# A change to a kernel

A Trainium2 kernel in raw Bass. Each change is traced through the code before it is run; then its result is given, and at the end why.

## The inputs

From the reference program:

~~~python
kernel_name = 'mk_adaln_ffn_d2_seqx_r8_d4e09d'
~~~

The reference program's inputs, by name, type and shape:

~~~text
x: float32 [4, 256, 256]
cond_2048: float32 [4, 256]
L0_cond_W_ih: float32 [256, 768]
L0_cond_W_hh: float32 [256, 768]
L0_cond_b_ih: float32 [768]
L0_cond_b_hh: float32 [768]
L0_ffn_router_w: float32 [256, 8]
L0_ffn_gate_up_w: float32 [8, 256, 256]
L0_ffn_down_w: float32 [8, 128, 256]
L0_ffn_shared_gate_w: float32 [256, 128]
L0_ffn_shared_up_w: float32 [256, 128]
L0_ffn_shared_down_w: float32 [128, 256]
L1_cond_b: float32 [256]
L1_ffn_router_w: float32 [8, 256]
L1_ffn_down_w: float32 [8, 16, 256]
L1_ffn_up_w: float32 [8, 256, 16]
~~~

## The kernel

This version passes the check below. Parts that the changes do not touch are left out, as marked.

~~~python
from contextlib import ExitStack
import concourse.bass as bass
from concourse import mybir
F32 = mybir.dt.float32
ALU = mybir.AluOpType
ACT = mybir.ActivationFunctionType
AX = mybir.AxisListType
P = 128
B = 4
D = 256
T = 256
HALVES = D // P
STEPS = P // B
CHUNKS = T // STEPS
G3 = 3 * D
HB = HALVES * B
QUADS = 4
QF = P // QUADS
BLOCK = HALVES * QF
E0, I0 = 8, 128
E1, I1 = 8, 16
UNITS = E0 + 1
TAPS = 4
CARRY = (TAPS - 1) * B
def build(nc, x_c, small_d, bias_d, w_ih_d, w_hh_d, r0_d, gu_d, dn_d, sg_d, su_d, sd_d, r1_d, d1_d, u1_d, out_c):
    with ExitStack() as ctx:
        def sb(name, shape, dt=F32):
            return ctx.enter_context(nc.sbuf_tensor(name, shape, dt))
        def bank(name, shape):
            return ctx.enter_context(nc.psum_tensor(name, shape, F32))
        def sem(name):
            return ctx.enter_context(nc.semaphore(name))
        w_ih = sb("w_ih", [P, HALVES, G3])
        w_hh = sb("w_hh", [P, HALVES, G3])
        gate_up = sb("gate_up", [P, UNITS, HALVES, 2 * I0])
        down = sb("down", [P, UNITS, D])
        router0 = sb("router0", [P, HALVES, E0])
        proj1 = sb("proj1", [P, HALVES, E1 * I1 + E1])
        up1 = sb("up1", [P, D])
        ident = sb("ident", [P, P])
# ... lines 41 to 48 left out
        before = sb("before", [P, E0, E0])
# ... lines 50 to 59 left out
        hist = sb("hist", [P, HALVES, P])
        moe0_x = sb("moe0_x", [P, HALVES, P])
# ... lines 62 to 66 left out
        pairs = sb("pairs", [P, E0, 2, E0])
        rank = sb("rank", [P, E0])
        probs = sb("probs", [P, E0])
        sig_gate = sb("sig_gate", [P, I0])
        act_gate = sb("act_gate", [P, I0])
        hidden0 = sb("hidden0", [P, I0])
        hidden0_c = sb("hidden0_c", [P, P])
        y = sb("y", [P, HALVES, P])
        hx1 = sb("hx1", [P, E1 * I1 + E1])
        top1 = sb("top1", [P, 1])
        neg_top1 = sb("neg_top1", [P, 1])
        sig_up = sb("sig_up", [P, E1])
        sig_dn = sb("sig_dn", [P, E1])
        expd = sb("expd", [P, E1])
        total = sb("total", [P, 1])
        weights = sb("weights", [P, E1])
        gate1 = sb("gate1", [P, E1])
        sig_hx = sb("sig_hx", [P, E1 * I1])
        act1 = sb("act1", [P, E1 * I1])
        gated1 = sb("gated1", [P, E1 * I1])
        gated1_c = sb("gated1_c", [P, P])
        out_sb = sb("out_sb", [P, HALVES, P])
        ps_r = bank("ps_r", [P, 512])
        ps_hn = bank("ps_hn", [P, 512])
        ps_z = bank("ps_z", [P, 512])
        ps_gi = bank("ps_gi", [P, 512])
        ps_gu = bank("ps_gu", [P, 512])
        ps_t = bank("ps_t", [P, 512])
# ... lines 95 to 117 left out
        hist_kept = sem("hist_kept")
# ... lines 119 to 124 left out
        moe0_x_ready = sem("moe0_x_ready")
        logits0_summed = sem("logits0_summed")
        logits0_ready = sem("logits0_ready")
# ... lines 128 to 132 left out
        hidden0_ready = sem("hidden0_ready")
        hidden0_turned = sem("hidden0_turned")
        hidden0_c_ready = sem("hidden0_c_ready")
# ... lines 136 to 139 left out
        hx1_ready = sem("hx1_ready")
        top1_ready = sem("top1_ready")
        exp_ready = sem("exp_ready")
        soft_step = sem("soft_step")
        sig_hx_ready = sem("sig_hx_ready")
        act1_ready = sem("act1_ready")
        gated1_ready = sem("gated1_ready")
        gated1_turned = sem("gated1_turned")
        gated1_c_ready = sem("gated1_c_ready")
        moe1_summed = sem("moe1_summed")
        out_ready = sem("out_ready")
        carried = sem("carried")
        WARM_UPS = 6
        SMALL_LOADS, MOE_LOADS = 2, 9
        CLEARS, BIASES, POOL_CONSTS = 10, 2 + HALVES, 5
        CONV_OPS = HALVES * TAPS
        RANK_OPS = 4
        SOFT_OPS = 9
        def gate_cols(w, k, gate, quad):
            cols = w[:, k, gate * D:(gate + 1) * D] if k is not None else w[:, gate * D:(gate + 1) * D]
            return cols.rearrange("p (c q f) -> p c q f", c=HALVES, q=QUADS)[:, :, quad, :]
        def gate_out(ps, quad):
            return ps[QF * quad:QF * quad + B, 0:BLOCK].rearrange("p (c f) -> p c f", c=HALVES)
        def slot(buf, slots, i):
            return buf.rearrange("p (b c n) -> p c b n", c=HALVES, n=slots)[:, :, :, i]
        def hid_cols(i, k=None):
            h = slot(hid[i % 2][:, 2:2 + 3 * HB], 3, 0)
            return h if k is None else h[:, k, :]
        def turned_slot(buf, slots, i):
            return buf.rearrange("p (f c n) -> p c f n", c=HALVES, n=slots)[:, :, :, i]
        def halves_of(block):
            return block.rearrange("p (c f) -> p c f", c=HALVES)
        def step_slots(i, half):
            steps = cand_in[:, 0:STEPS * 4 * HB].rearrange("p (s b c n) -> p s b c n", s=STEPS, b=B, c=HALVES)
            return steps[:, :, :, half, i]
        def runs_after(n, least):
            return not isinstance(n, int) or n >= least
        FIRST_LOOP, LAST_LOOP = 2, CHUNKS - 2
        def iterations(eng, run):
            run(0, gru=True, pre=True, moe0=False, moe1=False)
            run(1, gru=True, pre=True, moe0=True, moe1=False)
            with eng.Fori(FIRST_LOOP, LAST_LOOP + 1) as c:
                run(c, gru=True, pre=True, moe0=True, moe1=True)
            run(CHUNKS - 1, gru=True, pre=False, moe0=True, moe1=True)
            run(CHUNKS, gru=False, pre=False, moe0=True, moe1=True)
            run(CHUNKS + 1, gru=False, pre=False, moe0=False, moe1=True)
        TAIL_STEPS = STEPS + 1
        def turn_at(gru):
            return 3 if gru else 4
        def down_at(gru):
            return 5 if gru else 8
        def gu_bank(u, gru):
            return ps_gu if gru or u % 2 == 0 else ps_z
        def unit_of(s, at):
            u, rest = divmod(s - at, 3)
            return u if rest == 0 and 0 <= u < UNITS else None
        block = ctx.enter_context(nc.Block())
        @block.sync
        def _(sp):
# ... lines 199 to 202 left out
            sp.dma_start(w_hh[:, :, :], w_hh_d).then_inc(loaded_gru, 16)
            sp.dma_start(gate_up[:, 1:UNITS, :, :], gu_d).then_inc(loaded_moe, 16)
            sp.dma_start(down[:, 1:UNITS, :], dn_d).then_inc(loaded_moe, 16)
            sp.dma_start(router0[:, :, :], r0_d).then_inc(loaded_moe, 16)
            sp.dma_start(gate_up[:, 0, :, 0:I0], sg_d).then_inc(loaded_moe, 16)
            sp.dma_start(gate_up[:, 0, :, I0:2 * I0], su_d).then_inc(loaded_moe, 16)
            sp.dma_start(down[:, 0, :], sd_d).then_inc(loaded_moe, 16)
            sp.dma_start(proj1[:, :, 0:E1 * I1], d1_d).then_inc(loaded_moe, 16)
            sp.dma_start(proj1[:, :, E1 * I1:E1 * I1 + E1], r1_d).then_inc(loaded_moe, 16)
            sp.dma_start(up1[:, :], u1_d).then_inc(loaded_moe, 16)
            def run(c, gru, pre, moe0, moe1):
                if pre:
                    sp.wait_ge(in_summed, c + 1)
                    sp.dma_start(x_pre[:, :, :], x_c[c + 1].rearrange("p (c t) -> p c t", c=HALVES))\
                      .then_inc(x_pre_loaded, 16)
                if moe0:
                    if runs_after(c, 2):
                        sp.wait_ge(x1_ready, c - 1)
                    sp.dma_start(x_res[:, :, :], x_c[c - 1].rearrange("p (c t) -> p c t", c=HALVES))\
                      .then_inc(x_res_loaded, 16)
                if moe1:
                    sp.wait_ge(out_ready, c - 1)
                    sp.dma_start(out_c[c - 2].rearrange("p (c t) -> p c t", c=HALVES), out_sb[:, :, :])\
                      .then_inc(stored, 16)
            iterations(sp, run)
            sp.wait_ge(stored, 16 * CHUNKS)
        @block.gpsimd
        def _(pool):
            nc.gpsimd.memset(ident[:, :], 0.0).then_inc(pool_const, 1)
            nc.gpsimd.memset(before[:, :, :], 1.0).then_inc(pool_const, 1)
            nc.gpsimd.memset(ones[:, :, :], 1.0).then_inc(pool_const, 1)
            pool.wait_ge(pool_const, 3)
            nc.gpsimd.affine_select(out=ident[:, :], in_=ident[:, :], compare_op=ALU.not_equal, fill=1.0, base=0,
                                    pattern=[[-1, P]], channel_multiplier=1).then_inc(pool_const, 1)
            nc.gpsimd.affine_select(out=before[:, :, :], in_=before[:, :, :], compare_op=ALU.is_gt, fill=0.0, base=0,
                                    pattern=[[1, E0], [-1, E0]], channel_multiplier=0).then_inc(pool_const, 1)
            def run(c, gru, pre, moe0, moe1):
                if not gru:
                    return
                for s in range(STEPS):
                    pool.wait_ge(h_ready, STEPS * c + s + 2)
                    nc.gpsimd.tensor_tensor(hist[:, :, B * s:B * s + B], hid_cols(s + 1), ones[:, :, 0:B], ALU.mult)\
                      .then_inc(hist_kept, 1)
                if runs_after(c, 1):
                    pool.wait_ge(gu_summed, UNITS * c)
                pool.wait_ge(hist_kept, STEPS * (c + 1))
                nc.gpsimd.tensor_tensor(moe0_x[:, :, :], hist[:, :, :], ones[:, :, :], ALU.mult)\
                  .then_inc(moe0_x_ready, 1)
                pool.wait_ge(moe0_x_ready, c + 1)
            iterations(pool, run)
        @block.scalar
        def _(act):
            def copy_gi_z(q):
                act.wait_ge(gi_summed, q + 1)
                if runs_after(q, 1):
                    act.wait_ge(gi_used, q)
                nc.scalar.activation(gi_z[:, :], ps_gi[:, 0:D], ACT.Copy).then_inc(gi_z_ready, 1)
            def place_gi_r(q):
                for half in range(HALVES):
                    nc.scalar.activation(
                        gi_r[:, half, :, :],
                        ps_gi[:, D + half * P:D + (half + 1) * P].rearrange("p (s b) -> p s b", b=B),
                        ACT.Identity, bias=r_bias[:, half:half + 1]).then_inc(gi_r_ready, 1)
            def place_in(q):
                act.wait_ge(in_summed, q + 1)
                for half in range(HALVES):
                    nc.scalar.activation(step_slots(2, half),
                                         ps_moe1[:, half * P:(half + 1) * P].rearrange("p (s b) -> p s b", b=B),
                                         ACT.Identity, bias=b_in[:, half:half + 1]).then_inc(in_ready, 1)
# ... lines 272 to 276 left out
            def gru_step(c, s):
                n = STEPS * c + s
                act.wait_ge(r_arg_ready, n + 1)
                nc.scalar.activation(slot(cand_mul[:, :], 4, 2), r_arg[:, :, :], ACT.Sigmoid).then_inc(cand_parts, 1)
                act.wait_ge(z_summed, n + 1)
                nc.scalar.activation(z_rows[:, :], ps_z[:, 0:BLOCK], ACT.Sigmoid).then_inc(z_rows_ready, 1)
                act.wait_ge(arg_ready, n + 1)
                four_in = cand_out[:, :].rearrange("p (j four) -> p j four", four=4)[:, :, 2:4]
                trip_out = hid[s % 2][:, 2:2 + 3 * HB].rearrange("p (j three) -> p j three", three=3)[:, :, 1:3]
                nc.scalar.activation(trip_out, four_in, ACT.Tanh, scale=-1.0).then_inc(upd_parts, 1)
            def run(c, gru, pre, moe0, moe1):
                for s in range(STEPS if gru else TAIL_STEPS):
                    if gru:
                        gru_step(c, s)
                    if moe0:
                        q = c - 1
                        if s == 2:
                            act.wait_ge(logits0_ready, q + 1)
                            nc.scalar.activation(sig0[:, :], logits0[:, :], ACT.Sigmoid).then_inc(sig0_ready, 1)
                        u = unit_of(s, 1)
                        if u is not None:
                            n = UNITS * q + u
                            act.wait_ge(gu_summed, n + 1)
                            if u == 0:
                                if runs_after(q, 1):
                                    act.wait_ge(hidden0_ready, n)
                                nc.scalar.activation(sig_gate[:, :], gu_bank(u, gru)[:, 0:I0], ACT.Sigmoid)\
                                  .then_inc(sig_gate_ready, 1)
                            else:
                                act.wait_ge(hidden0_ready, n)
                                if u == 1:
                                    act.wait_ge(rank0_step, RANK_OPS * (q + 1))
                                nc.scalar.activation(sig_gate[:, :], gu_bank(u, gru)[:, 0:I0], ACT.Sigmoid,
                                                     scale=probs[:, u - 1:u]).then_inc(sig_gate_ready, 1)
                        u = unit_of(s, turn_at(gru))
                        if u is not None:
                            n = UNITS * q + u
                            act.wait_ge(hidden0_turned, n + 1)
                            if runs_after(n, 1):
                                act.wait_ge(down_summed, n)
                            nc.scalar.activation(hidden0_c[:, :], ps_t[:, 0:P], ACT.Copy).then_inc(hidden0_c_ready, 1)
                    if moe1:
                        q = c - 2
                        if s == 11:
                            act.wait_ge(top1_ready, 2 * (q + 1))
                            nc.scalar.activation(sig_up[:, :], hx1[:, E1 * I1:E1 * I1 + E1], ACT.Sigmoid,
                                                 bias=neg_top1[:, 0:1]).then_inc(exp_ready, 1)
                            nc.scalar.activation(sig_dn[:, :], hx1[:, E1 * I1:E1 * I1 + E1], ACT.Sigmoid,
                                                 bias=top1[:, 0:1], scale=-1.0).then_inc(exp_ready, 1)
                            nc.scalar.activation(sig_hx[:, :], hx1[:, 0:E1 * I1], ACT.Sigmoid).then_inc(sig_hx_ready, 1)
                        if s == 19:
                            act.wait_ge(gated1_turned, q + 1)
                            nc.scalar.activation(gated1_c[:, :], ps_moe1[:, D:D + P], ACT.Copy).then_inc(gated1_c_ready, 1)
                    if pre:
                        if s == STEPS - 2:
                            copy_gi_z(c + 1)
                        if s == STEPS - 1:
                            place_gi_r(c + 1)
                            place_in(c + 1)
            iterations(act, run)
        @block.vector
        def _(dve):
# ... lines 339 to 343 left out
            nc.vector.tensor_tensor(z_bias[:, :], z_bias_rows[:, 0, :], z_bias_rows[:, 1, :], ALU.add)\
              .then_inc(biases_ready, 1)
            nc.vector.tensor_tensor(r_bias[:, :], b_ir, b_hr, ALU.add).then_inc(biases_ready, 1)
            dve.wait_ge(cleared, CLEARS)
            nc.vector.memset(slot(cand_mul[:, :], 4, 1), 1.0).then_inc(masks_ready, 1)
# ... lines 349 to 357 left out
            def turn_rh(c, n, s):
                dve.wait_ge(r_summed, n + 1)
                nc.vector.transpose(turned_r[:, :], ps_r[:, 0:BLOCK]).then_inc(r_turned, 1)
                if s == 0:
                    dve.wait_ge(gi_r_ready, HALVES * (c + 1))
# ... lines 363 to 366 left out
                nc.vector.transpose(turned_slot(cand_in[:, 4 * HB * s:4 * HB * s + 4 * BLOCK], 4, 1),
                                    halves_of(ps_hn[:, 0:BLOCK])).then_inc(cand_parts, 1)
            def candidate(c, n, s):
                dve.wait_ge(cand_parts, 2 * (n + 1))
                if s == 0:
                    dve.wait_ge(in_ready, HALVES * (c + 1))
                nc.vector.tensor_tensor_scan(cand_out[:, :], cand_mul[:, :], cand_in[:, 4 * HB * s:4 * HB * (s + 1)],
                                             0.0, ALU.mult, ALU.add).then_inc(arg_ready, 1)
            def turn_z(n):
                dve.wait_ge(z_rows_ready, n + 1)
                nc.vector.transpose(turned_slot(upd_mul[:, :], 3, 2), halves_of(z_rows[:, :])).then_inc(upd_parts, 1)
            def update(n, s):
                dve.wait_ge(upd_parts, 2 * (n + 1))
                if runs_after(n, 2):
                    dve.wait_ge(hist_kept, n - 1)
                nc.vector.tensor_tensor_scan(hid[(s + 1) % 2][:, 0:3 * HB], upd_mul[:, 0:3 * HB],
                                             hid[s % 2][:, 2:2 + 3 * HB], 0.0, ALU.mult, ALU.add).then_inc(h_ready, 1)
            def compare(values, which, op):
                at_j = values[:, None, :].to_broadcast([P, E0, E0])
                at_e = values[:, :, None].to_broadcast([P, E0, E0])
                return nc.vector.tensor_tensor(pairs[:, :, which, :], at_j, at_e, op)
            def unit_hidden(q, u, ps_gu):
                n = UNITS * q + u
                dve.wait_ge(sig_gate_ready, n + 1)
                if u == 0:
                    nc.vector.tensor_tensor(act_gate[:, :], ps_gu[:, 0:I0], sig_gate[:, :], ALU.mult)\
                      .then_inc(act_gate_ready, 1)
                else:
                    nc.vector.scalar_tensor_tensor(act_gate[:, :], ps_gu[:, 0:I0], probs[:, u - 1:u], sig_gate[:, :],
                                                   ALU.mult, ALU.mult).then_inc(act_gate_ready, 1)
                dve.wait_ge(act_gate_ready, n + 1)
                if runs_after(n, 1):
                    dve.wait_ge(hidden0_turned, n)
                if u == 0:
                    nc.vector.tensor_tensor(hidden0[:, :], ps_gu[:, I0:2 * I0], act_gate[:, :], ALU.mult)\
                      .then_inc(hidden0_ready, 1)
                else:
                    nc.vector.scalar_tensor_tensor(hidden0[:, :], ps_gu[:, I0:2 * I0], probs[:, u - 1:u],
                                                   act_gate[:, :], ALU.mult, ALU.mult).then_inc(hidden0_ready, 1)
            def moe0_part(q, s, gru):
                if s == 2:
                    dve.wait_ge(logits0_summed, q + 1)
                    nc.vector.tensor_copy(logits0[:, :], ps_t[:, 0:E0]).then_inc(logits0_ready, 1)
                if s == 3:
                    dve.wait_ge(logits0_ready, q + 1)
                    compare(logits0, 0, ALU.is_gt)
                    compare(logits0, 1, ALU.is_equal).then_inc(rank0_step, 1)
                    dve.wait_ge(rank0_step, RANK_OPS * q + 1)
                    nc.vector.tensor_tensor(pairs[:, :, 1, :], pairs[:, :, 1, :], before[:, :, :], ALU.mult)\
                      .then_inc(rank0_step, 1)
                if s == 4:
                    dve.wait_ge(rank0_step, RANK_OPS * q + 2)
                    nc.vector.tensor_reduce(rank[:, :], pairs[:, :, :, :], AX.XY, ALU.add).then_inc(rank0_step, 1)
                    dve.wait_ge(rank0_step, RANK_OPS * q + 3)
                    dve.wait_ge(sig0_ready, q + 1)
                    nc.vector.scalar_tensor_tensor(probs[:, :], rank[:, :], 1.5, sig0[:, :], ALU.is_lt, ALU.mult)\
                      .then_inc(rank0_step, 1)
                u = unit_of(s, 2)
                if u is not None:
                    unit_hidden(q, u, gu_bank(u, gru))
                if s == (STEPS - 2 if gru else TAIL_STEPS - 1):
                    dve.wait_ge(down_summed, UNITS * (q + 1))
                    dve.wait_ge(x_res_loaded, 16 * (q + 1))
                    if runs_after(q, 1):
                        dve.wait_ge(carried, q)
                    nc.vector.tensor_tensor(x1[:, :, CARRY:CARRY + P],
                                            ps_moe0[:, 0:D].rearrange("p (c t) -> p c t", c=HALVES), x_res[:, :, :],
                                            ALU.add).then_inc(x1_ready, 1)
            def conv(q, tap):
                for half in range(HALVES):
                    src = x1[:, half, B * tap:B * tap + P]
                    w = cond[:, half, tap:tap + 1]
                    if tap == 0:
                        if runs_after(q, 1):
                            dve.wait_ge(proj1_summed, q)
                        nc.vector.tensor_scalar(y[:, half, :], src, w, conv_b[:, half:half + 1], ALU.mult, ALU.add)\
                          .then_inc(conv_step, 1)
                    else:
                        dve.wait_ge(conv_step, CONV_OPS * q + HALVES * (tap - 1) + half + 1)
                        nc.vector.scalar_tensor_tensor(y[:, half, :], src, w, y[:, half, :], ALU.mult, ALU.add)\
                          .then_inc(conv_step, 1)
            def soft_before(q, k):
                dve.wait_ge(soft_step, SOFT_OPS * q + k - 1)
            def moe1_part(q, s):
                if s == 0:
                    dve.wait_ge(x1_ready, q + 1)
                if s in (0, 1, 6, 7):
                    conv(q, (0, 1, 6, 7).index(s))
                if s == 10:
                    dve.wait_ge(proj1_summed, q + 1)
                    nc.vector.tensor_copy(hx1[:, :], ps_moe1[:, 0:E1 * I1 + E1]).then_inc(hx1_ready, 1)
                    dve.wait_ge(hx1_ready, q + 1)
                    nc.vector.tensor_reduce(top1[:, :], hx1[:, E1 * I1:E1 * I1 + E1], AX.X, ALU.max)\
                      .then_inc(top1_ready, 1)
                    dve.wait_ge(top1_ready, 2 * q + 1)
                    nc.vector.tensor_scalar(neg_top1[:, :], top1[:, :], -1.0, None, ALU.mult).then_inc(top1_ready, 1)
                if s == 12:
                    dve.wait_ge(exp_ready, 2 * (q + 1))
                    nc.vector.reciprocal(sig_dn[:, :], sig_dn[:, :]).then_inc(soft_step, 1)
                    soft_before(q, 2)
                    nc.vector.tensor_tensor(expd[:, :], sig_up[:, :], sig_dn[:, :], ALU.mult).then_inc(soft_step, 1)
                    soft_before(q, 3)
                    nc.vector.tensor_reduce(total[:, :], expd[:, :], AX.X, ALU.add).then_inc(soft_step, 1)
                if s == 13:
                    soft_before(q, 4)
                    nc.vector.reciprocal(total[:, :], total[:, :]).then_inc(soft_step, 1)
                    soft_before(q, 5)
                    nc.vector.tensor_scalar(weights[:, :], expd[:, :], total[:, 0:1], None, ALU.mult)\
                      .then_inc(soft_step, 1)
                if s == 15:
                    soft_before(q, 6)
                    compare(weights, 0, ALU.is_gt)
                    compare(weights, 1, ALU.is_equal).then_inc(soft_step, 1)
                    soft_before(q, 7)
                    nc.vector.tensor_tensor(pairs[:, :, 1, :], pairs[:, :, 1, :], before[:, :, :], ALU.mult)\
                      .then_inc(soft_step, 1)
                if s == 16:
                    soft_before(q, 8)
                    nc.vector.tensor_reduce(rank[:, :], pairs[:, :, :, :], AX.XY, ALU.add).then_inc(soft_step, 1)
                    soft_before(q, 9)
                    nc.vector.scalar_tensor_tensor(gate1[:, :], rank[:, :], 1.5, weights[:, :], ALU.is_lt, ALU.mult)\
                      .then_inc(soft_step, 1)
                if s == 18:
                    dve.wait_ge(sig_hx_ready, q + 1)
                    nc.vector.tensor_tensor(act1[:, :], hx1[:, 0:E1 * I1], sig_hx[:, :], ALU.mult)\
                      .then_inc(act1_ready, 1)
                    dve.wait_ge(act1_ready, q + 1)
                    dve.wait_ge(soft_step, SOFT_OPS * (q + 1))
                    nc.vector.tensor_tensor(gated1[:, :].rearrange("p (e i) -> p e i", e=E1),
                                            act1[:, :].rearrange("p (e i) -> p e i", e=E1),
                                            gate1[:, :, None].to_broadcast([P, E1, I1]), ALU.mult)\
                      .then_inc(gated1_ready, 1)
                if s == 24:
                    dve.wait_ge(moe1_summed, q + 1)
                    if runs_after(q, 1):
                        dve.wait_ge(stored, 16 * q)
                    nc.vector.tensor_tensor(out_sb[:, :, :], ps_moe1[:, 0:D].rearrange("p (c t) -> p c t", c=HALVES),
                                            x1[:, :, CARRY:CARRY + P], ALU.add).then_inc(out_ready, 1)
                if s == 25:
                    nc.vector.tensor_copy(x1[:, :, 0:CARRY], x1[:, :, P:P + CARRY]).then_inc(carried, 1)
            def run(c, gru, pre, moe0, moe1):
                for s in range(STEPS if gru else TAIL_STEPS):
                    if gru:
                        n = STEPS * c + s
                        turn_rh(c, n, s)
                        candidate(c, n, s)
                        turn_z(n)
                        update(n, s)
                    if moe0:
                        moe0_part(c - 1, s, gru)
                    if moe1:
                        moe1_part(c - 2, s)
            iterations(dve, run)
        @block.tensor
        def _(pe):
            def input_z(q, s):
                n = STEPS * q + s
                if s == 0:
                    pe.wait_ge(gi_z_ready, q + 1)
                if runs_after(n, 1):
                    pe.wait_ge(z_rows_ready, n)
                for quad in range(QUADS):
                    last = nc.tensor.matmul(gate_out(ps_z, quad), ident[:, B * s:B * s + B],
                                            gate_cols(gi_z, None, 0, quad), start=True, stop=False,
                                            skip_group_check=True)
                if s == STEPS - 1:
                    last.then_inc(gi_used, 1)
            def gru_step(c, s):
                n = STEPS * c + s
                pe.wait_ge(h_ready, n + 1)
                for ps, gate, summed in ((ps_r, 0, r_summed), (ps_hn, 2, hn_summed), (ps_z, 1, z_summed)):
                    for k in range(HALVES):
                        for quad in range(QUADS):
                            last = nc.tensor.matmul(gate_out(ps, quad), hid_cols(s, k), gate_cols(w_hh, k, gate, quad),
                                                    start=(gate != 1 and k == 0), stop=(k == HALVES - 1),
                                                    skip_group_check=True)
                    last.then_inc(summed, 1)
            COLS = D // P
            PRE_PARTS = COLS + HALVES * COLS + HALVES * HALVES
            def pre_rz(q, j):
                if j == 0:
                    if runs_after(q, 1):
                        pe.wait_ge(gi_z_ready, q)
                        pe.wait_ge(gi_r_ready, HALVES * q)
                if j == COLS:
                    pe.wait_ge(x_pre_loaded, 16 * (q + 1))
                k, col = j // COLS - 1, j % COLS
                if k < 0:
                    nc.tensor.matmul(ps_gi[:, P * col:P * (col + 1)], ones[0:1, 0, :], z_bias[0:1, P * col:P * (col + 1)],
                                     start=(col == 0), stop=False, skip_group_check=True)
                elif k < HALVES:
                    nc.tensor.matmul(ps_gi[:, P * col:P * (col + 1)], x_pre[:, k, :],
                                     w_ih[:, k, D + P * col:D + P * (col + 1)], start=False, stop=(k == HALVES - 1),
                                     skip_group_check=True)
                else:
                    half, k = divmod(j - COLS - HALVES * COLS, HALVES)
                    last = nc.tensor.matmul(ps_gi[:, D + half * P:D + (half + 1) * P],
                                            w_ih[:, k, half * P:(half + 1) * P], x_pre[:, k, :], start=False,
                                            stop=(k == HALVES - 1), skip_group_check=True)
                if j == PRE_PARTS - 1:
                    last.then_inc(gi_summed, 1)
            def pre_in(q, j, moe1_done):
                half, k = j // HALVES, j % HALVES
                if j == 0:
                    if runs_after(q, 1):
                        pe.wait_ge(in_ready, HALVES * q)
                    if moe1_done is not None:
                        pe.wait_ge(out_ready, moe1_done)
                last = nc.tensor.matmul(ps_moe1[:, half * P:(half + 1) * P],
                                        w_ih[:, k, 2 * D + half * P:2 * D + (half + 1) * P], x_pre[:, k, :],
                                        start=(j == 0), stop=(k == HALVES - 1), skip_group_check=True)
                if j == 2 * HALVES - 1:
                    last.then_inc(in_summed, 1)
            def moe0_part(q, s, gru):
                u = unit_of(s, 0)
                if u is not None:
                    n = UNITS * q + u
                    if u == 0:
                        pe.wait_ge(moe0_x_ready, q + 1)
                    if gru and runs_after(n, 1):
                        pe.wait_ge(hidden0_ready, n)
                    elif not gru:
                        pe.wait_ge(hidden0_ready, n - 1)
                    nc.tensor.matmul(gu_bank(u, gru)[:, 0:2 * I0], moe0_x[:, 0, :], gate_up[:, u, 0, :], start=True, stop=False)
                u = unit_of(s, 1)
                if u is not None:
                    last = nc.tensor.matmul(gu_bank(u, gru)[:, 0:2 * I0], moe0_x[:, 1, :], gate_up[:, u, 1, :], start=False,
                                            stop=True)
                    last.then_inc(gu_summed, 1)
                if s == 2:
                    if runs_after(q, 1):
                        pe.wait_ge(hidden0_c_ready, UNITS * q)
                    for k in range(HALVES):
                        last = nc.tensor.matmul(ps_t[:, 0:E0], moe0_x[:, k, :], router0[:, k, :], start=(k == 0),
                                                stop=(k == HALVES - 1))
                    last.then_inc(logits0_summed, 1)
                u = unit_of(s, turn_at(gru))
                if u is not None:
                    n = UNITS * q + u
                    pe.wait_ge(hidden0_ready, n + 1)
                    if u == 0:
                        pe.wait_ge(logits0_ready, q + 1)
                    else:
                        pe.wait_ge(hidden0_c_ready, n)
                    nc.tensor.transpose(ps_t[:, 0:P], hidden0[:, :], ident[:, :]).then_inc(hidden0_turned, 1)
                u = unit_of(s, down_at(gru))
                if u is not None:
                    n = UNITS * q + u
                    pe.wait_ge(hidden0_c_ready, n + 1)
                    if u == 0 and runs_after(q, 1):
                        pe.wait_ge(x1_ready, q)
                    for half in range(HALVES):
                        last = nc.tensor.matmul(ps_moe0[:, half * P:(half + 1) * P],
                                                down[:, u, half * P:(half + 1) * P], hidden0_c[:, :],
                                                start=(u == 0 and half == 0), stop=(u == UNITS - 1),
                                                skip_group_check=True)
                    last.then_inc(down_summed, 1)
            def moe1_part(q, s):
                if s in (8, 10):
                    k = (8, 10).index(s)
                    if k == 0:
                        pe.wait_ge(conv_step, CONV_OPS * (q + 1))
                        placed = min(q + 3, CHUNKS) if isinstance(q, int) else q + 3
                        pe.wait_ge(in_ready, HALVES * placed)
                        if runs_after(q, 1):
                            pe.wait_ge(out_ready, q)
                    last = nc.tensor.matmul(ps_moe1[:, 0:E1 * I1 + E1], y[:, k, :], proj1[:, k, :], start=(k == 0),
                                            stop=(k == HALVES - 1))
                    if k == HALVES - 1:
                        last.then_inc(proj1_summed, 1)
                if s == 19:
                    pe.wait_ge(gated1_ready, q + 1)
                    pe.wait_ge(hx1_ready, q + 1)
                    nc.tensor.transpose(ps_moe1[:, D:D + P], gated1[:, :], ident[:, :]).then_inc(gated1_turned, 1)
                if s in (20, 22):
                    half = (20, 22).index(s)
                    if half == 0:
                        pe.wait_ge(gated1_c_ready, q + 1)
                    last = nc.tensor.matmul(ps_moe1[:, half * P:(half + 1) * P], up1[:, half * P:(half + 1) * P],
                                            gated1_c[:, :], start=(half == 0), stop=True, skip_group_check=True)
                    if half == HALVES - 1:
                        last.then_inc(moe1_summed, 1)
            RZ_AT = (1, 2, 4, 5, 7, 11, 13, 14, 16, 17)
            IN_AT = (27, 27, 28, 28)
            def pre_part(q, s, moe1_done):
                for j, at in enumerate(RZ_AT):
                    if at == s:
                        pre_rz(q, j)
                for j, at in enumerate(IN_AT):
                    if at == s:
                        pre_in(q, j, moe1_done)
            def keep_warm():
                nc.tensor.matmul(ps_gu[:, 0:D], ident[:, :], ones[:, :, :], start=True, stop=True)
            def run(c, gru, pre, moe0, moe1):
                if isinstance(c, int) and c == 1:
                    pe.wait_ge(loaded_moe, 16 * MOE_LOADS)
                for s in range(STEPS if gru else TAIL_STEPS):
                    if gru:
                        gru_step(c, s)
                    if moe0:
                        moe0_part(c - 1, s, gru)
                    if moe1:
                        moe1_part(c - 2, s)
                    if pre:
                        pre_part(c + 1, s, c - 1 if moe1 else None)
                    if gru and not moe0 and s not in IN_AT:
                        keep_warm()
                    if gru and s < STEPS - 1:
                        input_z(c, s + 1)
                    elif pre:
                        input_z(c + 1, 0)
            pe.wait_ge(pool_const, POOL_CONSTS)
            for _ in range(WARM_UPS):
                keep_warm()
            pe.wait_ge(biases_ready, BIASES)
            pe.wait_ge(cleared, CLEARS)
            pe.wait_ge(loaded_in, 16)
            for j in range(PRE_PARTS):
                pre_rz(0, j)
            for j in range(2 * HALVES):
                pre_in(0, j, None)
            input_z(0, 0)
            pe.wait_ge(loaded_gru, 16)
            iterations(pe, run)
def kernel(x, cond_2048, L0_cond_W_ih, L0_cond_W_hh, L0_cond_b_ih, L0_cond_b_hh, L0_ffn_router_w, L0_ffn_gate_up_w,
# ... lines 692 to 696 left out
    def halves(w):
        w = np.asarray(w)
        return w.reshape((HALVES, P) + w.shape[1:]).swapaxes(0, 1)
# ... lines 700 to 720 left out
    args = [nc.dram_tensor(name, a.shape, mybir.dt.from_np(a.dtype), kind="ExternalInput").ap()
            for name, a in arrays.items()]
    out = nc.dram_tensor("out_c", (CHUNKS, P, D), F32, kind="ExternalOutput").ap()
# ... lines 724 to 727 left out
~~~

## The check

Each version is built for the chip and then run in the instruction-level simulator with its race detector on. The run must end, and the outputs must be finite and agree with the reference within bounds. A version can fail by a data race, a semaphore race, a deadlock, NaN or inf, wrong values, a read of memory that it has not written, or a refusal by the build. The simulator fills memory that was never written with NaN and refuses most reads of bytes that still belong to an earlier tile.

## Change 1, to the kernel above

~~~diff
--- before.py
+++ after.py
@@ -79,7 +79,7 @@
         sig_dn = sb("sig_dn", [P, E1])
         expd = sb("expd", [P, E1])
         total = sb("total", [P, 1])
-        weights = sb("weights", [P, E1])
+        chosen = sb("chosen", [P, E1])
         gate1 = sb("gate1", [P, E1])
         sig_hx = sb("sig_hx", [P, E1 * I1])
         act1 = sb("act1", [P, E1 * I1])
@@ -140,6 +140,7 @@
         hx1_ready = sem("hx1_ready")
         top1_ready = sem("top1_ready")
         exp_ready = sem("exp_ready")
+        rank1_step = sem("rank1_step")
         soft_step = sem("soft_step")
         sig_hx_ready = sem("sig_hx_ready")
         act1_ready = sem("act1_ready")
@@ -149,12 +150,14 @@
         moe1_summed = sem("moe1_summed")
         out_ready = sem("out_ready")
         carried = sem("carried")
-        WARM_UPS = 6
+        WARM_UPS = 5
         SMALL_LOADS, MOE_LOADS = 2, 9
         CLEARS, BIASES, POOL_CONSTS = 10, 2 + HALVES, 5
         CONV_OPS = HALVES * TAPS
+        TAIL_BANKS = 4
         RANK_OPS = 4
-        SOFT_OPS = 9
+        RANK1_OPS = 3
+        SOFT_OPS = 6
         def gate_cols(w, k, gate, quad):
             cols = w[:, k, gate * D:(gate + 1) * D] if k is not None else w[:, gate * D:(gate + 1) * D]
             return cols.rearrange("p (c q f) -> p c q f", c=HALVES, q=QUADS)[:, :, quad, :]
@@ -183,13 +186,15 @@
             run(CHUNKS - 1, gru=True, pre=False, moe0=True, moe1=True)
             run(CHUNKS, gru=False, pre=False, moe0=True, moe1=True)
             run(CHUNKS + 1, gru=False, pre=False, moe0=False, moe1=True)
-        TAIL_STEPS = STEPS + 1
         def turn_at(gru):
-            return 3 if gru else 4
+            return 3 if gru else 8
         def down_at(gru):
-            return 5 if gru else 8
+            return 5 if gru else 11
+        TAIL_STEPS = 3 * (UNITS - 1) + down_at(False) + 1
         def gu_bank(u, gru):
-            return ps_gu if gru or u % 2 == 0 else ps_z
+            return ps_gu if gru else (ps_gu, ps_z, ps_r, ps_hn)[u % TAIL_BANKS]
+        def rank0_at(gru):
+            return 2 if gru else 1
         def unit_of(s, at):
             u, rest = divmod(s - at, 3)
             return u if rest == 0 and 0 <= u < UNITS else None
@@ -243,6 +248,8 @@
                     pool.wait_ge(h_ready, STEPS * c + s + 2)
                     nc.gpsimd.tensor_tensor(hist[:, :, B * s:B * s + B], hid_cols(s + 1), ones[:, :, 0:B], ALU.mult)\
                       .then_inc(hist_kept, 1)
+                if isinstance(c, int) and c == CHUNKS - 1:
+                    return
                 if runs_after(c, 1):
                     pool.wait_ge(gu_summed, UNITS * c)
                 pool.wait_ge(hist_kept, STEPS * (c + 1))
@@ -290,7 +297,7 @@
                         gru_step(c, s)
                     if moe0:
                         q = c - 1
-                        if s == 2:
+                        if s == rank0_at(gru):
                             act.wait_ge(logits0_ready, q + 1)
                             nc.scalar.activation(sig0[:, :], logits0[:, :], ACT.Sigmoid).then_inc(sig0_ready, 1)
                         u = unit_of(s, 1)
@@ -317,7 +324,7 @@
                             nc.scalar.activation(hidden0_c[:, :], ps_t[:, 0:P], ACT.Copy).then_inc(hidden0_c_ready, 1)
                     if moe1:
                         q = c - 2
-                        if s == 11:
+                        if s == 13:
                             act.wait_ge(top1_ready, 2 * (q + 1))
                             nc.scalar.activation(sig_up[:, :], hx1[:, E1 * I1:E1 * I1 + E1], ACT.Sigmoid,
                                                  bias=neg_top1[:, 0:1]).then_inc(exp_ready, 1)
@@ -404,17 +411,17 @@
                     nc.vector.scalar_tensor_tensor(hidden0[:, :], ps_gu[:, I0:2 * I0], probs[:, u - 1:u],
                                                    act_gate[:, :], ALU.mult, ALU.mult).then_inc(hidden0_ready, 1)
             def moe0_part(q, s, gru):
-                if s == 2:
+                if s == rank0_at(gru):
                     dve.wait_ge(logits0_summed, q + 1)
                     nc.vector.tensor_copy(logits0[:, :], ps_t[:, 0:E0]).then_inc(logits0_ready, 1)
-                if s == 3:
+                if s == rank0_at(gru) + 1:
                     dve.wait_ge(logits0_ready, q + 1)
                     compare(logits0, 0, ALU.is_gt)
                     compare(logits0, 1, ALU.is_equal).then_inc(rank0_step, 1)
                     dve.wait_ge(rank0_step, RANK_OPS * q + 1)
                     nc.vector.tensor_tensor(pairs[:, :, 1, :], pairs[:, :, 1, :], before[:, :, :], ALU.mult)\
                       .then_inc(rank0_step, 1)
-                if s == 4:
+                if s == rank0_at(gru) + 2:
                     dve.wait_ge(rank0_step, RANK_OPS * q + 2)
                     nc.vector.tensor_reduce(rank[:, :], pairs[:, :, :, :], AX.XY, ALU.add).then_inc(rank0_step, 1)
                     dve.wait_ge(rank0_step, RANK_OPS * q + 3)
@@ -445,51 +452,47 @@
                         dve.wait_ge(conv_step, CONV_OPS * q + HALVES * (tap - 1) + half + 1)
                         nc.vector.scalar_tensor_tensor(y[:, half, :], src, w, y[:, half, :], ALU.mult, ALU.add)\
                           .then_inc(conv_step, 1)
-            def soft_before(q, k):
-                dve.wait_ge(soft_step, SOFT_OPS * q + k - 1)
             def moe1_part(q, s):
                 if s == 0:
                     dve.wait_ge(x1_ready, q + 1)
                 if s in (0, 1, 6, 7):
                     conv(q, (0, 1, 6, 7).index(s))
-                if s == 10:
+                logits = hx1[:, E1 * I1:E1 * I1 + E1]
+                if s == 12:
                     dve.wait_ge(proj1_summed, q + 1)
                     nc.vector.tensor_copy(hx1[:, :], ps_moe1[:, 0:E1 * I1 + E1]).then_inc(hx1_ready, 1)
                     dve.wait_ge(hx1_ready, q + 1)
-                    nc.vector.tensor_reduce(top1[:, :], hx1[:, E1 * I1:E1 * I1 + E1], AX.X, ALU.max)\
-                      .then_inc(top1_ready, 1)
+                    nc.vector.tensor_reduce(top1[:, :], logits, AX.X, ALU.max).then_inc(top1_ready, 1)
+                    compare(logits, 0, ALU.is_gt)
                     dve.wait_ge(top1_ready, 2 * q + 1)
                     nc.vector.tensor_scalar(neg_top1[:, :], top1[:, :], -1.0, None, ALU.mult).then_inc(top1_ready, 1)
-                if s == 12:
+                if s == 13:
+                    compare(logits, 1, ALU.is_equal).then_inc(rank1_step, 1)
+                    dve.wait_ge(rank1_step, RANK1_OPS * q + 1)
+                    nc.vector.tensor_tensor(pairs[:, :, 1, :], pairs[:, :, 1, :], before[:, :, :], ALU.mult)\
+                      .then_inc(rank1_step, 1)
+                    dve.wait_ge(rank1_step, RANK1_OPS * q + 2)
+                    nc.vector.tensor_reduce(rank[:, :], pairs[:, :, :, :], AX.XY, ALU.add).then_inc(rank1_step, 1)
+                if s == 15:
                     dve.wait_ge(exp_ready, 2 * (q + 1))
                     nc.vector.reciprocal(sig_dn[:, :], sig_dn[:, :]).then_inc(soft_step, 1)
-                    soft_before(q, 2)
+                    dve.wait_ge(soft_step, SOFT_OPS * q + 1)
                     nc.vector.tensor_tensor(expd[:, :], sig_up[:, :], sig_dn[:, :], ALU.mult).then_inc(soft_step, 1)
-                    soft_before(q, 3)
+                    dve.wait_ge(soft_step, SOFT_OPS * q + 2)
                     nc.vector.tensor_reduce(total[:, :], expd[:, :], AX.X, ALU.add).then_inc(soft_step, 1)
-                if s == 13:
-                    soft_before(q, 4)
-                    nc.vector.reciprocal(total[:, :], total[:, :]).then_inc(soft_step, 1)
-                    soft_before(q, 5)
-                    nc.vector.tensor_scalar(weights[:, :], expd[:, :], total[:, 0:1], None, ALU.mult)\
-                      .then_inc(soft_step, 1)
-                if s == 15:
-                    soft_before(q, 6)
-                    compare(weights, 0, ALU.is_gt)
-                    compare(weights, 1, ALU.is_equal).then_inc(soft_step, 1)
-                    soft_before(q, 7)
-                    nc.vector.tensor_tensor(pairs[:, :, 1, :], pairs[:, :, 1, :], before[:, :, :], ALU.mult)\
+                    dve.wait_ge(rank1_step, RANK1_OPS * (q + 1))
+                    nc.vector.scalar_tensor_tensor(chosen[:, :], rank[:, :], 1.5, expd[:, :], ALU.is_lt, ALU.mult)\
                       .then_inc(soft_step, 1)
                 if s == 16:
-                    soft_before(q, 8)
-                    nc.vector.tensor_reduce(rank[:, :], pairs[:, :, :, :], AX.XY, ALU.add).then_inc(soft_step, 1)
-                    soft_before(q, 9)
-                    nc.vector.scalar_tensor_tensor(gate1[:, :], rank[:, :], 1.5, weights[:, :], ALU.is_lt, ALU.mult)\
-                      .then_inc(soft_step, 1)
-                if s == 18:
+                    dve.wait_ge(soft_step, SOFT_OPS * q + 3)
+                    nc.vector.reciprocal(total[:, :], total[:, :]).then_inc(soft_step, 1)
                     dve.wait_ge(sig_hx_ready, q + 1)
                     nc.vector.tensor_tensor(act1[:, :], hx1[:, 0:E1 * I1], sig_hx[:, :], ALU.mult)\
                       .then_inc(act1_ready, 1)
+                    dve.wait_ge(soft_step, SOFT_OPS * q + 5)
+                    nc.vector.tensor_scalar(gate1[:, :], chosen[:, :], total[:, 0:1], None, ALU.mult)\
+                      .then_inc(soft_step, 1)
+                if s == 18:
                     dve.wait_ge(act1_ready, q + 1)
                     dve.wait_ge(soft_step, SOFT_OPS * (q + 1))
                     nc.vector.tensor_tensor(gated1[:, :].rearrange("p (e i) -> p e i", e=E1),
@@ -577,38 +580,34 @@
                                         start=(j == 0), stop=(k == HALVES - 1), skip_group_check=True)
                 if j == 2 * HALVES - 1:
                     last.then_inc(in_summed, 1)
+            def moe0_logits(q, x):
+                if runs_after(q, 1):
+                    pe.wait_ge(hidden0_c_ready, UNITS * q)
+                for k in range(HALVES):
+                    last = nc.tensor.matmul(ps_t[:, 0:E0], x[:, k, :], router0[:, k, :], start=(k == 0),
+                                            stop=(k == HALVES - 1))
+                last.then_inc(logits0_summed, 1)
             def moe0_part(q, s, gru):
+                x = moe0_x if gru else hist
+                if s == 0 and gru:
+                    pe.wait_ge(moe0_x_ready, q + 1)
+                elif s == 0:
+                    pe.wait_ge(hist_kept, T)
+                    moe0_logits(q, x)
                 u = unit_of(s, 0)
                 if u is not None:
-                    n = UNITS * q + u
-                    if u == 0:
-                        pe.wait_ge(moe0_x_ready, q + 1)
-                    if gru and runs_after(n, 1):
+                    n = UNITS * q + u - (0 if gru else TAIL_BANKS - 1)
+                    if runs_after(n, 1):
                         pe.wait_ge(hidden0_ready, n)
-                    elif not gru:
-                        pe.wait_ge(hidden0_ready, n - 1)
-                    nc.tensor.matmul(gu_bank(u, gru)[:, 0:2 * I0], moe0_x[:, 0, :], gate_up[:, u, 0, :], start=True, stop=False)
+                    nc.tensor.matmul(gu_bank(u, gru)[:, 0:2 * I0], x[:, 0, :], gate_up[:, u, 0, :], start=True,
+                                     stop=False)
                 u = unit_of(s, 1)
                 if u is not None:
-                    last = nc.tensor.matmul(gu_bank(u, gru)[:, 0:2 * I0], moe0_x[:, 1, :], gate_up[:, u, 1, :], start=False,
-                                            stop=True)
+                    last = nc.tensor.matmul(gu_bank(u, gru)[:, 0:2 * I0], x[:, 1, :], gate_up[:, u, 1, :],
+                                            start=False, stop=True)
                     last.then_inc(gu_summed, 1)
-                if s == 2:
-                    if runs_after(q, 1):
-                        pe.wait_ge(hidden0_c_ready, UNITS * q)
-                    for k in range(HALVES):
-                        last = nc.tensor.matmul(ps_t[:, 0:E0], moe0_x[:, k, :], router0[:, k, :], start=(k == 0),
-                                                stop=(k == HALVES - 1))
-                    last.then_inc(logits0_summed, 1)
-                u = unit_of(s, turn_at(gru))
-                if u is not None:
-                    n = UNITS * q + u
-                    pe.wait_ge(hidden0_ready, n + 1)
-                    if u == 0:
-                        pe.wait_ge(logits0_ready, q + 1)
-                    else:
-                        pe.wait_ge(hidden0_c_ready, n)
-                    nc.tensor.transpose(ps_t[:, 0:P], hidden0[:, :], ident[:, :]).then_inc(hidden0_turned, 1)
+                if s == 2 and gru:
+                    moe0_logits(q, x)
                 u = unit_of(s, down_at(gru))
                 if u is not None:
                     n = UNITS * q + u
@@ -621,6 +620,15 @@
                                                 start=(u == 0 and half == 0), stop=(u == UNITS - 1),
                                                 skip_group_check=True)
                     last.then_inc(down_summed, 1)
+                u = unit_of(s, turn_at(gru))
+                if u is not None:
+                    n = UNITS * q + u
+                    pe.wait_ge(hidden0_ready, n + 1)
+                    if u == 0:
+                        pe.wait_ge(logits0_ready, q + 1)
+                    else:
+                        pe.wait_ge(hidden0_c_ready, n)
+                    nc.tensor.transpose(ps_t[:, 0:P], hidden0[:, :], ident[:, :]).then_inc(hidden0_turned, 1)
             def moe1_part(q, s):
                 if s in (8, 10):
                     k = (8, 10).index(s)
@@ -655,6 +663,7 @@
                 for j, at in enumerate(IN_AT):
                     if at == s:
                         pre_in(q, j, moe1_done)
+            LONE_WARM_UPS = {7: 5, 18: 7}
             def keep_warm():
                 nc.tensor.matmul(ps_gu[:, 0:D], ident[:, :], ones[:, :, :], start=True, stop=True)
             def run(c, gru, pre, moe0, moe1):
@@ -669,8 +678,11 @@
                         moe1_part(c - 2, s)
                     if pre:
                         pre_part(c + 1, s, c - 1 if moe1 else None)
-                    if gru and not moe0 and s not in IN_AT:
+                    if gru and s not in IN_AT and (s > IN_AT[-1] or not moe0):
                         keep_warm()
+                    if not moe0 and not gru and s in LONE_WARM_UPS:
+                        for _ in range(LONE_WARM_UPS[s]):
+                            keep_warm()
                     if gru and s < STEPS - 1:
                         input_z(c, s + 1)
                     elif pre:
@@ -680,8 +692,10 @@
                 keep_warm()
             pe.wait_ge(biases_ready, BIASES)
             pe.wait_ge(cleared, CLEARS)
+            for j in range(COLS):
+                pre_rz(0, j)
             pe.wait_ge(loaded_in, 16)
-            for j in range(PRE_PARTS):
+            for j in range(COLS, PRE_PARTS):
                 pre_rz(0, j)
             for j in range(2 * HALVES):
                 pre_in(0, j, None)
~~~

### Trace

1. The hunks, in order.
 - SBUF: `weights` becomes `chosen`, [P, E1].
 - New semaphore `rank1_step`.
 - Constants: `WARM_UPS` 5, `TAIL_BANKS` 4, `RANK1_OPS` 3, `SOFT_OPS` 6.
 - Tail schedule (`gru=False`): `turn_at` 4 to 8, `down_at` 8 to 11, `TAIL_STEPS` = 3*8 + 11 + 1 = 36. `gu_bank` rotates ps_gu, ps_z, ps_r, ps_hn. `rank0_at` is 2, or 1 in the tail.
 - Pool: in run 7 it returns before writing `moe0_x`.
 - ACT: sig0 at `rank0_at`; the router sigmoids move from s = 11 to 13.
 - DVE moe0: the ranking follows `rank0_at`.
 - DVE moe1: ranking now on logits, at s = 12, 13, 15, 16; `soft_before` is removed.
 - PE moe0: `moe0_logits` split out, `hist` read in the tail, down placed before turn.
 - PE: extra `keep_warm` calls into ps_gu, and `LONE_WARM_UPS`.
 - PE startup: the bias part of `pre_rz` runs before `loaded_in`.

2. `chosen` and the counts. `soft_step` per chunk: reciprocal 1, expd 2, total 3, chosen 4, reciprocal of total 5, gate1 6; this equals `SOFT_OPS`. `gate1` waits for `SOFT_OPS * q + 5`, which covers both `chosen` and `total`. `rank1_step` per chunk: compare 1, mask 2, reduce 3; this equals `RANK1_OPS`. Before `chosen`, the wait is `RANK1_OPS * (q + 1)`, and the expd it reads is covered by the earlier wait for 2 steps. All the increments come from DVE. The counts agree.

3. Does the early `compare(logits, 0, ...)`, which has no increment, lose its order? It writes `pairs[:, :, 0, :]` after `hx1_ready`. The reduce at s = 13 waits for two later DVE instructions, and the Trainium skill calls the VectorE queue strict FIFO. The earlier reader of `pairs` in the runs with moe0, the moe0 reduce at s = 4 (s = 3 in the tail), was waited on through `rank0_step` before `probs`; in run CHUNKS + 1 it is the moe1 reduce of run CHUNKS, waited on through `rank1_step` before `chosen`. No conflict appears.

4. `hist` in the tail. Pool increments `hist_kept` 32 times in each of 8 runs, 256 = T, and PE waits `pe.wait_ge(hist_kept, T)`. Pool writes nothing afterwards. `moe0_x_ready` reaches 7 (c = 0..6), and the gru runs need at most q + 1 = 7 at c = 7. This closes with the wait on T.

5. Are ps_z, ps_r and ps_hn free for tail units 1, 2 and 3? `hist_kept` = 256 follows the last `h_ready`, hence the last `update`, which waited on `upd_parts` and so on the sigmoid and transpose chain. No `input_z` follows s = 31 of run 7, as `pre` is False. Part of `turn_rh` is left out, but its printed reads of ps_r and ps_hn precede that update on DVE. Reuse: unit 4 returns to ps_gu and waits for `hidden0_ready` >= 63 + 4 - 3 = 64, which is unit 0 finished. That is the right value.

6. The extra `keep_warm` at s = 29..31 with moe0: ps_gu's last reader is the hidden product of unit 8. PE's transpose of unit 8 at s = 3 + 24 = 27 waited for that `hidden0_ready`. At s = 7 and 18 of the last run, the transpose at s = 32 of the run before did the same. Both are ordered.

7. Startup: `pre_rz(0, j)` for j < COLS = 2 has k = -1 and reads only `ones` and `z_bias`. `pool_const` and `biases_ready` precede it. Fine.

8. Tail with later turns: can the engines still meet? Run c = CHUNKS = 8 has moe0 with q = 7 and moe1 with q = 6. On DVE, unit u is at s = 2 + 3u:
 `if runs_after(n, 1): dve.wait_ge(hidden0_turned, n)`
 with n = 63 + u, so the transpose of unit u - 1 must be done. PE does that transpose at s = 8 + 3(u - 1) = 5 + 3u. DVE thus sits at step 2 + 3u until PE gets through the turn of step 5 + 3u. PE must need nothing in between that DVE makes at or after 2 + 3u.

9. First trips, moe0 alone.
 - u = 0: DVE s = 2 needs 63 turns, present from chunk 6.
 - u = 1: DVE s = 5 needs turn 64, PE s = 8, which waits for `hidden0_ready` >= 64, made at DVE s = 2. Fine.
 - u = 2: DVE s = 8 needs turn 65, PE s = 11. Down of unit 0 comes first there and waits for `hidden0_c_ready` >= 64, which ACT makes at s = 8, after its sigmoid for u = 2 at s = 7 (needs `hidden0_ready` 65, DVE s = 5). Fine.
 So moe0 alone makes progress.

10. Now moe1 between them. PE s = 8 does its turn of unit 0 in `moe0_part`, then waits for `conv_step`; DVE, freed at s = 5, finishes conv at s = 7. Fine. PE s = 10 waits for nothing new. DVE s = 12 reads the projection PE finished at s = 10. Fine.

11. The next PE wait in moe1:
 `if s == 19: pe.wait_ge(gated1_ready, q + 1)`
 With q = 6 this needs 7. Its seventh increment comes from DVE's `if s == 18:` block in this same run. Before s = 18, DVE passes s = 17: `unit_of(17, 2)` gives divmod(15, 3) = (5, 0), so unit 5, n = 68, and DVE waits `hidden0_turned` >= 68, i.e. unit 4's transpose. PE issues that at s = 8 + 12 = 20.

12. Could PE reach 20 otherwise? At s = 17 it turns unit 3 (count 67). At s = 18 and 19 it issues unit 6's matmuls, with a wait for `hidden0_ready` >= 63 + 6 - 3 = 66, met. Then at s = 19 it waits for `gated1_ready` >= 7. No other instruction increments `hidden0_turned` or `gated1_ready`. So PE at s = 19 waits for DVE s = 18, DVE at s = 17 waits for PE s = 20, and each queue keeps its order. ACT cannot help: it increments neither semaphore, and its own s = 19 waits for `gated1_turned`.

13. Was this cycle there before? With `turn_at` 4, unit 4 turned at s = 16, ahead of the wait at 19, so DVE s = 17 was released. In the gru runs the turn is at s = 15. The cycle is new and only in run CHUNKS.

14. Weighing: the counts, banks and buffers examined are ordered, and no race was found earlier. The cycle of steps 11 and 12 holds on every schedule and uses printed lines only. The forecast is a deadlock in the tail run, PE stopped on `gated1_ready` and DVE on `hidden0_turned`.

Verdict before the run: it deadlocks (chance of passing: 3 in 100).

### Result

The version deadlocked.

~~~text
DeadlockException: Deadlock detected!
simulate(): machine quiescent with 8 timeline(s) still parked — deadlock:
  Core 0: DVE waits for PE, PE waits for DVE.
  The program has branches, so an instruction said to be still to come may never run.
  Core 0: DVE is stuck at I-3906 (TensorScalarPtr, kernel.py:411): hidden0_turned (Sem137) is 67 and must be >= 68. PE I-8394 (Matmult, kernel.py:631) would add 1, but comes 5 instructions after I-8387, where PE is stuck; 4 more instructions would add to it.
  Core 0: PE is stuck at I-8387 (EventSemaphore, just before kernel.py:648): gated1_ready (Sem150) is 6 and must be >= 7. DVE I-3909 (TensorTensor, kernel.py:498) would add 1, but comes 2 instructions after I-3906, where DVE is stuck; 1 more instruction would add to it.
  Core 0: SP is stuck at I-109 (DMACopy, kernel.py:230): out_ready (Sem154) is 6 and must be >= 7. DVE I-3922 (TensorTensor, kernel.py:506) would add 1, but comes 10 instructions after I-3906, where DVE is stuck; 1 more instruction would add to it.
  Core 0: ACT is stuck at I-1595 (Activation, kernel.py:316): hidden0_ready (Sem136) is 68 and must be >= 69. DVE I-3906 (TensorScalarPtr, kernel.py:411) would add 1, but DVE is stuck at it; 3 more instructions would add to it.
  Core 0: PL is stuck at I-8468 (EventSemaphore, just after kernel.py:249): barrier_Pool_Activation_PE_DVE_SP_gather (Sem96) is 0 and must be >= 4. SP I-8465 (Drain, just after kernel.py:230) would add 1, but comes 
~~~

## Trying a fix

Steps 11 and 12 found this. PE at line 648 needs `gated1_ready` 7 and has 6; DVE at line 411 needs `hidden0_turned` 68 and has 67. The turn of `gated1` must follow unit 4's turn, which `moe0_part` issues earlier within PE step 20.

~~~diff
--- before.py
+++ after.py
@@ -643,5 +643,5 @@
                     if k == HALVES - 1:
                         last.then_inc(proj1_summed, 1)
-                if s == 19:
+                if s == 20:
                     pe.wait_ge(gated1_ready, q + 1)
                     pe.wait_ge(hx1_ready, q + 1)
~~~

At tail step 20 PE turns unit 4 first, so DVE passes 17 and makes `gated1` at 18. ACT then reaches its step 19 copy, and the transpose still precedes the matmul that waits for `gated1_c_ready`. In gru runs ACT at 19 now waits for PE at 20, but its own step-19 recurrence is already issued. Later tail waits appear to close; the main risk is a race that the deadlock hid. Chance of passing: 91 in 100.

The patched version passed the check.

The pass confirms that the cycle is gone and that no second fault lay behind it under this check; the patched version was not run on a chip. The patch cures the fault and keeps the change's tail schedule. It gives up one step of lead for the `gated1` transpose in every run with moe1, although only run CHUNKS needs that; passing `gru` to `moe1_part` could confine the shift to the tail.

## Why change 1 failed

Each engine meets its waits in program order, and here each awaited increment lay behind the other engine's wait. What protected these lines was that unit 4's turn stood ahead of the `gated1_ready` wait in PE's queue. The change put it behind; the repair restores that order. A chip would hang as well (not run).

The trace in hindsight. The forecast of a deadlock was right, and steps 11 and 12 decided it. Step 13 recounts correctly why the earlier schedule escaped. ACT's stop in the message follows from the same DVE stop and is no separate fault. Step 5 leans on the partly left-out `turn_rh`, though on its printed reads; the verdict does not need it. The deadlocked run stopped before the tail ended, so it could not clear all of the bank reuse in steps 5 and 6; the patched version, which keeps that reuse, ran through it and passed the check.

To carry over. When a change moves one stage of a software-pipelined schedule, list for each engine the steps of its waits and of its increments, and look for a cycle, over two engines or more, in which each engine's wait stands ahead of the increment that the next one needs, including waits of the other work interleaved in that run.
